# Start-up loads of the token-embedding weight and first patch tile split into chunks with their own semaphores; filler matmuls around the expert-phase token transposes raised

A Trainium2 kernel in raw Bass, reviewed for correctness before it was run.

## The reference

~~~python
import numpy as np
import jax
import jax.numpy as jnp
def _softmax(x, axis=-1):
    return jax.nn.softmax(x, axis=axis)
def _gelu(x):
    return jax.nn.gelu(x, approximate=True)
def _silu(x):
    return jax.nn.silu(x)
def _sigmoid(x):
    return jax.nn.sigmoid(x)
def _layernorm(x, axis=-1, eps=1e-05):
    m = jnp.mean(x, axis=axis, keepdims=True)
    v = jnp.var(x, axis=axis, keepdims=True)
    return (x - m) / jnp.sqrt(v + eps)
def _scatter_add(tgt, idx, src, axis=0):
    return tgt.at[idx].add(src)
def _segment_sum(src, seg, n):
    return jax.ops.segment_sum(src, seg, n)
kernel_name = 'mk_vit_tower_d1_tok_img768_r4_a71a41'
def setup_inputs(seed: int=0):
    np.random.seed(seed)
    _w = jnp.asarray
    def _rec_inputs():
        import jax
        import jax.numpy as jnp
        _rk = jax.random.key(seed)
        x = -0.00016672 + 0.999947 * jax.random.normal(jax.random.fold_in(_rk, 1), (32, 3, 96, 96), jnp.float32)
        return x
    x = _rec_inputs()
    def _L0_tok_setup():
        import jax, jax.numpy as jnp
        import numpy as np
        PH = PW = 16
        key = jax.random.key(seed)
        k1, k2, k3 = jax.random.split(key, 3)
        B, C, H, W_ = (64, 3, 96, 96)
        embed_dim = 192
        patch_dim = C * PH * PW
        x = jax.random.normal(k1, (B, C, H, W_), dtype=jnp.float32)
        W = jax.random.normal(k2, (embed_dim, patch_dim), dtype=jnp.float32) * 0.02
        b = jax.random.normal(k3, (embed_dim,), dtype=jnp.float32) * 0.02
        return {'x': x, 'W': W, 'b': b}
    _L0_tok_all = _L0_tok_setup()
    _L0_tok_in = {k: v for k, v in _L0_tok_all.items() if k in ('W', 'b')}
    del _L0_tok_all
    def _L0_attn_setup():
        import jax, jax.numpy as jnp
        import numpy as np
        EPS = 1e-05
        B, T, C = (8, 512, 192)
        H = 4 * C
        LAYER_ID, N_LAYER = (4, 12)
        def _ln(x, w, b):
            mu = x.mean(-1, keepdims=True)
            var = ((x - mu) ** 2).mean(-1, keepdims=True)
            return (x - mu) / jnp.sqrt(var + EPS) * w + b
        def _wkv_scan(w, k, v):
            a0 = jnp.zeros(k.shape[1:], k.dtype)
            b0 = jnp.zeros_like(a0)
            m0 = jnp.full_like(a0, -1e+38)
            def step(carry, kv):
                a, b, m = carry
                kt, vt = kv
                mm = jnp.maximum(m + w, kt)
                e1 = jnp.exp(m + w - mm)
                e2 = jnp.exp(kt - mm)
                return ((e1 * a + e2 * vt, e1 * b + e2, mm), (a, b, m))
            _, (A, Bd, M) = jax.lax.scan(step, (a0, b0, m0), (k, v))
            return (A, Bd, M)
        def bi_wkv(w, u, k, v):
            kt = jnp.swapaxes(k, 0, 1)
            vt = jnp.swapaxes(v, 0, 1)
            af, bf, mf = _wkv_scan(w, kt, vt)
            ab, bb, mb = _wkv_scan(w, kt[::-1], vt[::-1])
            ab, bb, mb = (ab[::-1], bb[::-1], mb[::-1])
            kk = kt + u
            M = jnp.maximum(jnp.maximum(mf, mb), kk)
            ef = jnp.exp(mf - M)
            eb = jnp.exp(mb - M)
            ec = jnp.exp(kk - M)
            y = (ef * af + eb * ab + ec * vt) / (ef * bf + eb * bb + ec)
            return jnp.swapaxes(y, 0, 1)
        key = jax.random.key(seed)
        ks = jax.random.split(key, 9)
        x = jax.random.normal(ks[0], (B, T, C), jnp.float32)
        r01 = LAYER_ID / (N_LAYER - 1)
        h = np.arange(C, dtype=np.float64)
        decay = (-5.0 + 8.0 * (h / (C - 1)) ** (0.7 + 1.3 * r01)).astype(np.float32)
        zigzag = ((np.arange(C) + 1) % 3 - 1).astype(np.float32) * 0.5
        first = (np.float32(np.log(0.3)) + zigzag).astype(np.float32)
        s = 0.02
        return {'x': x, 'ln1_w': jnp.ones((C,), jnp.float32), 'ln1_b': jnp.zeros((C,), jnp.float32), 'ln2_w': jnp.ones((C,), jnp.float32), 'ln2_b': jnp.zeros((C,), jnp.float32), 'decay': jnp.asarray(decay), 'first': jnp.asarray(first), 'Wk_a': s * jax.random.normal(ks[1], (C, C), jnp.float32), 'Wv_a': s * jax.random.normal(ks[2], (C, C), jnp.float32), 'Wr_a': s * jax.random.normal(ks[3], (C, C), jnp.float32), 'Wo_a': s * jax.random.normal(ks[4], (C, C), jnp.float32), 'Wk_f': s * jax.random.normal(ks[5], (H, C), jnp.float32), 'Wv_f': s * jax.random.normal(ks[6], (C, H), jnp.float32), 'Wr_f': s * jax.random.normal(ks[7], (C, C), jnp.float32)}
    _L0_attn_all = _L0_attn_setup()
    _L0_attn_in = {k: v for k, v in _L0_attn_all.items() if k in ('ln1_w', 'ln1_b', 'ln2_w', 'ln2_b', 'decay', 'first', 'Wk_a', 'Wv_a', 'Wr_a', 'Wo_a', 'Wk_f', 'Wv_f', 'Wr_f')}
    del _L0_attn_all
    def _L0_ffn_setup():
        import jax, jax.numpy as jnp
        import numpy as np
        B, N, D, H, E, HID, TOPK = (8, 197, 192, 12, 8, 768, 2)
        def _layernorm(x, w, b, eps=1e-05):
            mu = jnp.mean(x, axis=-1, keepdims=True)
            var = jnp.mean((x - mu) ** 2, axis=-1, keepdims=True)
            return (x - mu) * jax.lax.rsqrt(var + eps) * w + b
        key = jax.random.key(seed)
        ks = jax.random.split(key, 8)
        s = 0.02
        return {'x': jax.random.normal(ks[0], (B, N, D), jnp.float32), 'norm1_w': jnp.ones((D,), jnp.float32), 'norm1_b': jnp.zeros((D,), jnp.float32), 'qkv_w': jax.random.normal(ks[1], (3 * D, D), jnp.float32) * s, 'qkv_b': jnp.zeros((3 * D,), jnp.float32), 'proj_w': jax.random.normal(ks[2], (D, D), jnp.float32) * s, 'proj_b': jnp.zeros((D,), jnp.float32), 'norm2_w': jnp.ones((D,), jnp.float32), 'norm2_b': jnp.zeros((D,), jnp.float32), 'w_gate': jax.random.normal(ks[3], (D, E), jnp.float32) * s, 'W1': jax.random.normal(ks[4], (E, D, HID), jnp.float32) * s, 'b1': jnp.zeros((E, HID), jnp.float32), 'W2': jax.random.normal(ks[5], (E, HID, D), jnp.float32) * s, 'b2': jnp.zeros((E, D), jnp.float32)}
    _L0_ffn_all = _L0_ffn_setup()
    _L0_ffn_in = {k: v for k, v in _L0_ffn_all.items() if k in ('norm1_w', 'norm1_b', 'qkv_w', 'qkv_b', 'proj_w', 'proj_b', 'norm2_w', 'norm2_b', 'w_gate', 'W1', 'b1', 'W2', 'b2')}
    del _L0_ffn_all
    return {'x': x, 'L0_tok_W': _L0_tok_in['W'], 'L0_tok_b': _L0_tok_in['b'], 'L0_attn_ln1_w': _L0_attn_in['ln1_w'], 'L0_attn_ln1_b': _L0_attn_in['ln1_b'], 'L0_attn_ln2_w': _L0_attn_in['ln2_w'], 'L0_attn_ln2_b': _L0_attn_in['ln2_b'], 'L0_attn_decay': _L0_attn_in['decay'], 'L0_attn_first': _L0_attn_in['first'], 'L0_attn_Wk_a': _L0_attn_in['Wk_a'], 'L0_attn_Wv_a': _L0_attn_in['Wv_a'], 'L0_attn_Wr_a': _L0_attn_in['Wr_a'], 'L0_attn_Wo_a': _L0_attn_in['Wo_a'], 'L0_attn_Wk_f': _L0_attn_in['Wk_f'], 'L0_attn_Wv_f': _L0_attn_in['Wv_f'], 'L0_attn_Wr_f': _L0_attn_in['Wr_f'], 'L0_ffn_norm1_w': _L0_ffn_in['norm1_w'], 'L0_ffn_norm1_b': _L0_ffn_in['norm1_b'], 'L0_ffn_qkv_w': _L0_ffn_in['qkv_w'], 'L0_ffn_qkv_b': _L0_ffn_in['qkv_b'], 'L0_ffn_proj_w': _L0_ffn_in['proj_w'], 'L0_ffn_proj_b': _L0_ffn_in['proj_b'], 'L0_ffn_norm2_w': _L0_ffn_in['norm2_w'], 'L0_ffn_norm2_b': _L0_ffn_in['norm2_b'], 'L0_ffn_w_gate': _L0_ffn_in['w_gate'], 'L0_ffn_W1': _L0_ffn_in['W1'], 'L0_ffn_b1': _L0_ffn_in['b1'], 'L0_ffn_W2': _L0_ffn_in['W2'], 'L0_ffn_b2': _L0_ffn_in['b2']}
def reference(x, L0_tok_W, L0_tok_b, L0_attn_ln1_w, L0_attn_ln1_b, L0_attn_ln2_w, L0_attn_ln2_b, L0_attn_decay, L0_attn_first, L0_attn_Wk_a, L0_attn_Wv_a, L0_attn_Wr_a, L0_attn_Wo_a, L0_attn_Wk_f, L0_attn_Wv_f, L0_attn_Wr_f, L0_ffn_norm1_w, L0_ffn_norm1_b, L0_ffn_qkv_w, L0_ffn_qkv_b, L0_ffn_proj_w, L0_ffn_proj_b, L0_ffn_norm2_w, L0_ffn_norm2_b, L0_ffn_w_gate, L0_ffn_W1, L0_ffn_b1, L0_ffn_W2, L0_ffn_b2):
    import jax
    import jax.numpy as jnp
    def _L0_tok_ref(x, W, b):
        import jax, jax.numpy as jnp
        import numpy as np
        PH = PW = 16
        B, C, H, Wd = x.shape
        Hp, Wp = (H // PH, Wd // PW)
        patches = x.reshape(B, C, Hp, PH, Wp, PW)
        patches = patches.transpose(0, 2, 4, 1, 3, 5).reshape(B, Hp * Wp, C * PH * PW)
        return jnp.einsum('bnp,ep->bne', patches, W) + b
    def _L0_attn_ref(x, ln1_w, ln1_b, ln2_w, ln2_b, decay, first, Wk_a, Wv_a, Wr_a, Wo_a, Wk_f, Wv_f, Wr_f):
        import jax, jax.numpy as jnp
        import numpy as np
        EPS = 1e-05
        B, T, C = (8, 512, 192)
        H = 4 * C
        LAYER_ID, N_LAYER = (4, 12)
        def _ln(x, w, b):
            mu = x.mean(-1, keepdims=True)
            var = ((x - mu) ** 2).mean(-1, keepdims=True)
            return (x - mu) / jnp.sqrt(var + EPS) * w + b
        def _wkv_scan(w, k, v):
            a0 = jnp.zeros(k.shape[1:], k.dtype)
            b0 = jnp.zeros_like(a0)
            m0 = jnp.full_like(a0, -1e+38)
            def step(carry, kv):
                a, b, m = carry
                kt, vt = kv
                mm = jnp.maximum(m + w, kt)
                e1 = jnp.exp(m + w - mm)
                e2 = jnp.exp(kt - mm)
                return ((e1 * a + e2 * vt, e1 * b + e2, mm), (a, b, m))
            _, (A, Bd, M) = jax.lax.scan(step, (a0, b0, m0), (k, v))
            return (A, Bd, M)
        def bi_wkv(w, u, k, v):
            kt = jnp.swapaxes(k, 0, 1)
            vt = jnp.swapaxes(v, 0, 1)
            af, bf, mf = _wkv_scan(w, kt, vt)
            ab, bb, mb = _wkv_scan(w, kt[::-1], vt[::-1])
            ab, bb, mb = (ab[::-1], bb[::-1], mb[::-1])
            kk = kt + u
            M = jnp.maximum(jnp.maximum(mf, mb), kk)
            ef = jnp.exp(mf - M)
            eb = jnp.exp(mb - M)
            ec = jnp.exp(kk - M)
            y = (ef * af + eb * ab + ec * vt) / (ef * bf + eb * bb + ec)
            return jnp.swapaxes(y, 0, 1)
        Bn, Tn, Cn = x.shape
        h = _ln(x, ln1_w, ln1_b)
        k = h @ Wk_a.T
        v = h @ Wv_a.T
        sr = jax.nn.sigmoid(h @ Wr_a.T)
        y = bi_wkv(decay / Tn, first / Tn, k, v)
        x = x + sr * y @ Wo_a.T
        h = _ln(x, ln2_w, ln2_b)
        kf = jnp.square(jax.nn.relu(h @ Wk_f.T))
        x = x + jax.nn.sigmoid(h @ Wr_f.T) * (kf @ Wv_f.T)
        return x
    def _L0_ffn_ref(x, norm1_w, norm1_b, qkv_w, qkv_b, proj_w, proj_b, norm2_w, norm2_b, w_gate, W1, b1, W2, b2):
        import jax, jax.numpy as jnp
        import numpy as np
        B, N, D, H, E, HID, TOPK = (8, 197, 192, 12, 8, 768, 2)
        def _layernorm(x, w, b, eps=1e-05):
            mu = jnp.mean(x, axis=-1, keepdims=True)
            var = jnp.mean((x - mu) ** 2, axis=-1, keepdims=True)
            return (x - mu) * jax.lax.rsqrt(var + eps) * w + b
        Bx, Nx, C = x.shape
        hd = C // H
        scale = hd ** (-0.5)
        xn = _layernorm(x, norm1_w, norm1_b)
        qkv = (xn @ qkv_w.T + qkv_b).reshape(Bx, Nx, 3, H, hd).transpose(2, 0, 3, 1, 4)
        q, k, v = (qkv[0], qkv[1], qkv[2])
        attn = jax.nn.softmax(jnp.einsum('bhqd,bhkd->bhqk', q, k) * scale, axis=-1)
        o = jnp.einsum('bhqk,bhkd->bqhd', attn, v).reshape(Bx, Nx, C)
        x = x + (o @ proj_w.T + proj_b)
        xn2 = _layernorm(x, norm2_w, norm2_b).reshape(-1, C)
        T = xn2.shape[0]
        logits = xn2 @ w_gate
        top_vals, top_idx = jax.lax.top_k(logits, TOPK)
        gates = jax.nn.softmax(top_vals, axis=-1)
        gates_full = jnp.zeros((T, E), xn2.dtype).at[jnp.arange(T)[:, None], top_idx].add(gates)
        def body(acc, p):
            w1, bb1, w2, bb2, g = p
            h = jax.nn.gelu(xn2 @ w1 + bb1, approximate=False)
            return (acc + g[:, None] * (h @ w2 + bb2), None)
        moe_out, _ = jax.lax.scan(body, jnp.zeros_like(xn2), (W1, b1, W2, b2, gates_full.T))
        return x + moe_out.reshape(Bx, Nx, C)
    h = _L0_tok_ref(x, L0_tok_W, L0_tok_b)
    h = h + _L0_attn_ref(_layernorm(h, axis=-1), L0_attn_ln1_w, L0_attn_ln1_b, L0_attn_ln2_w, L0_attn_ln2_b, L0_attn_decay, L0_attn_first, L0_attn_Wk_a, L0_attn_Wv_a, L0_attn_Wr_a, L0_attn_Wo_a, L0_attn_Wk_f, L0_attn_Wv_f, L0_attn_Wr_f)
    h = h + _L0_ffn_ref(_layernorm(h, axis=-1), L0_ffn_norm1_w, L0_ffn_norm1_b, L0_ffn_qkv_w, L0_ffn_qkv_b, L0_ffn_proj_w, L0_ffn_proj_b, L0_ffn_norm2_w, L0_ffn_norm2_b, L0_ffn_w_gate, L0_ffn_W1, L0_ffn_b1, L0_ffn_W2, L0_ffn_b2)
    return h
_drawn_inputs = setup_inputs
def setup_inputs(seed=0):
    import zlib
    import numpy as np
    out = dict(_drawn_inputs(seed))
    spreads = {'L0_attn_ln1_w': (1.0, 0.6),
     'L0_attn_ln1_b': (0.0, 0.8),
     'L0_attn_ln2_w': (1.0, 0.6),
     'L0_attn_ln2_b': (0.0, 0.8),
     'L0_ffn_norm1_w': (1.0, 0.6),
     'L0_ffn_norm1_b': (0.0, 0.8),
     'L0_ffn_qkv_b': (0.0, 0.631),
     'L0_ffn_proj_b': (0.0, 0.581),
     'L0_ffn_norm2_w': (1.0, 0.6),
     'L0_ffn_norm2_b': (0.0, 2.0),
     'L0_ffn_b1': (0.0, 2.0),
     'L0_ffn_b2': (0.0, 0.815)}
    factors = {'L0_attn_decay': 8.0,
     'L0_attn_first': 31.191,
     'L0_attn_Wk_a': 8.0,
     'L0_attn_Wv_a': 8.0,
     'L0_attn_Wr_a': 8.0,
     'L0_attn_Wo_a': 8.0,
     'L0_attn_Wk_f': 3.219,
     'L0_attn_Wv_f': 2.953,
     'L0_attn_Wr_f': 8.0,
     'L0_ffn_qkv_w': 7.914,
     'L0_ffn_proj_w': 3.899,
     'L0_ffn_W1': 3.608}
    for name, (base, spread) in spreads.items():
        noise = np.random.default_rng([zlib.crc32(name.encode()), seed]).standard_normal(out[name].shape)
        drawn = base * np.exp(spread * noise) if base else spread * noise
        out[name] = jnp.asarray(drawn.astype(out[name].dtype))
    for name, factor in factors.items():
        out[name] = (out[name] * factor).astype(out[name].dtype)
    return out
~~~

## The kernel before

This version passed the check below.

Parts that the change does not touch are left out, as marked.

~~~python
from contextlib import ExitStack
import concourse.bass as bass
from concourse import mybir
F32 = mybir.dt.float32
I32 = mybir.dt.int32
U32 = mybir.dt.uint32
ALU = mybir.AluOpType
ACT = mybir.ActivationFunctionType
AX = mybir.AxisListType
B, NT, C = 32, 36, 192
TOK = B * NT
PD = 768
KP = PD // 128
G = 4
GI = B // G
GT = GI * NT
T = 128
TILES = TOK // T
C1 = C - 128
HID = 768
HB = HID // 128
NH, HD = 12, 16
HS = 3
NS = NH // HS
HW = HD + 1
SW = HS * HW
NR = C // 32
E = 8
MT = (2 * TOK + E * 127) // 128
FULL = 2 * TOK // 128
XW = 256 + E
EPS = 1e-5
FAR = -1e38
SPLIT = (0, 2, 4, 6, TILES)
BATCH = {"a": (0, 3, 5, 7, TILES), "2": SPLIT, "b": SPLIT, "g": SPLIT}
BT = 3
# ... lines 37 to 44 left out
def cuts(t, n):
    marks = sorted({T * t, T * t + T} | {x for x in range(0, TOK, n) if T * t < x < T * t + T})
    out = []
    for lo, hi in zip(marks, marks[1:]):
        a, b = lo - T * t, hi - T * t
        if a == 32 and b > 64:
            out += [(lo // n, 32, 64), (lo // n, 64, b)]
        else:
            out.append((lo // n, a, b))
    return out
WHOLE = 1.5 * 2.0 ** 30
WHOLE64 = 1.5 * 2.0 ** 29
CI = 16
IC = CI + CI // 2
PITCH = NT + 1
WL = IC * PITCH + 1
WS = WL + 1
WN = IC * NT
CONST = [("ident", 128), ("iota", 128), ("before", T), ("ones", T), ("head0", 8), ("head1", 4),
         ("slab", C), ("slot", MT + 1), ("token", TILES), ("spare", 1), ("keep", E * TILES),
         ("tile", TILES), ("power", 6)]
CHAN = ["ln1_w", "ln1_b", "ln2_w", "ln2_b", "n1_w", "n1_b", "n2_w", "n2_b", "decay", "first",
# ... lines 67 to 73 left out
CAT, CN = offsets(CONST)
VAT = {name: 2 * i for i, name in enumerate(CHAN)}
ORDER = """
tok:0 tok:1 tok:2 stats:a:0 apply:a:0 tok:3 tok:4 tok:5 turn:a:0 kvr:0:0 stats:a:1 apply:a:1 turn:a:1 kvr:0:1 wkv:0:0
wkv:0:1 kvr:1:0 wkv:0:2 kvr:1:1 sub:0:0 wexp:0:0 wexp:0:1 sub:0:1 wexp:0:2 wexp:0:3 wexp:0:4 wkv:0:3 tok:6 wkv:0:4
tok:7 tok:8 stats:a:2 stats:a:3 apply:a:2 apply:a:3 turn:a:2 turn:a:3 kvr:2:0 kvr:2:1 wexp:0:5 wkv:0:5 sum:0:0 wkv:0:6
sum:0:1 rc:0 wkv:0:7 kvr:0:2 kvr:0:3 wkv:1:0 wkv:1:1 wo:0 hx:0 wo:1 kvr:1:3 hx:1 sub:1:0 wexp:1:0 wexp:1:1 wkv:1:2
stats:2:0 kvr:1:2 sub:1:1 wkv:1:3 wexp:1:2 wexp:1:3 wexp:1:4 apply:2:0 turn:2:0 wkv:1:4 stats:2:1 kf:0:0 apply:2:1
kf:1:0 kf:2:0 kvr:2:2 kvr:2:3 wexp:1:5 wkv:1:5 sum:1:0 wkv:1:6 sum:1:1 rc:1 wkv:1:7 rv:0 rv:1 turn:2:1 wo:2 hx:2 ff:0
wo:3 hx:3 stats:2:2 stats:2:3 apply:2:2 apply:2:3 kf:0:1 kf:1:1 kf:2:1 turn:2:2 turn:2:3 stats:b:0 apply:b:0 turn:b:0
rv:2 rv:3 ff:1 kf:0:2 kf:1:2 kf:2:2 vt:0 stats:b:1 apply:b:1 turn:b:1 rv:4 qk:0 rv:5 spread:0:0 spread:1:0 kf:0:3
kf:1:3 kf:2:3 ff:2 stats:b:2 apply:b:2 turn:b:2 vl:0:0 vm:0:0 sc:0:0 sc:1:0 s:0 s:1 exp:0 exp:1 s:2 exp:2 s:3 s:4 s:5
exp:3 exp:4 rv:6 rv:7 exp:5 rv:8 ff:3 vt:1 pt:0 pt:1 vl:1:0 stats:b:3 qk:1 spread:1:1 spread:0:1 vt:2 apply:b:3
turn:b:3 pv:0 pv:1 pt:2 pt:3 ot:0 sc:0:1 s:6 sc:1:1 s:7 s:8 s:9 s:10 exp:6 exp:7 vm:1:0 qk:2 spread:1:2 s:11
spread:0:2 ot:1 pv:2 pv:3 vl:0:1 vl:1:1 exp:8 exp:9 exp:10 exp:11 vt:3 ot:2 sc:0:2 s:12 vm:0:1 vm:1:1 s:13 s:14 exp:12
exp:13 sc:1:2 s:15 s:16 s:17 pt:4 pt:5 qk:3 spread:0:3 ot:3 spread:1:3 pv:4 pv:5 pt:6 proj:0 stats:g:0 pt:7 ot:4 pv:6
ot:5 pv:7 vl:0:2 vl:1:2 apply:g:0 sc:0:3 s:18 exp:14 exp:15 exp:16 exp:17 s:19 s:20 s:21 vm:0:2 pt:8 pt:9 ot:6 ot:7
pv:8 exp:18 exp:19 exp:20 pv:9 proj:1 vm:1:2 exp:21 turn:g:0 sc:1:3 s:22 pt:10 stats:g:1 s:23 exp:22 vl:0:3 pt:11 ot:8
ot:9 exp:23 pv:10 pv:11 vl:1:3 logits:0 vm:0:3 ot:10 pt:12 apply:g:1 pt:13 base:0 proj:2 stats:g:2 ot:11 turn:g:1
vm:1:3 pv:12 pv:13 pt:14 pt:15 ot:12 ot:13 apply:g:2 pv:14 pv:15 turn:g:2 ot:14 ot:15 proj:3 stats:g:3 logits:1
logits:2 apply:g:3 base:1 base:2 base:3 turn:g:3 logits:3
"""
def schedule():
    return [tuple(int(x) if x.isdigit() and not (i == 1 and s[:5] in ("stats", "apply") or s[:4] == "turn" and i == 1) else x
                  for i, x in enumerate(s.split(":"))) for s in ORDER.split()]
FILL = "kvr:0:0=4 kvr:0:1=3 logits:2=3 turn:g:3=5 logits:3=3 rank=6 list=14 xt:0=5"
def fillers():
    return {s.split("=")[0]: int(s.split("=")[1]) for s in FILL.split()}
WKV_PARTS = 8
WARM = 4
TWICE = "2b"
ON_ACT = "a2 a3 20 21 22 23"
TOK_BY_ACT = range(5, TILES)
def kvr_blocks(w):
    return range(1) if w == 1 else range(2)
def kf_blocks(part):
    return range(2 * part, 2 * part + 2)
def jobs_of(step):
    kind, x = step[0], step[-1]
    if kind in ("tok", "rv"):
        return [(kind, x)]
    if kind == "turn":
        return [("turn", step[1], x, b) for b in range(2)]
    if kind == "sub":
        return [("sub", step[1], x, i) for i in range(3)]
    if kind == "sum":
        return [("sum", step[1], x, i) for i in range(3)]
    if kind == "kvr":
        return [("kvr", x, step[1], b) for b in kvr_blocks(step[1])]
    if kind == "wo":
        return [("wo", t) for t in tiles_of("2", x)]
# ... lines 125 to 134 left out
    if kind == "proj":
        return [("proj", t) for t in tiles_of("g", x)]
    if kind == "logits":
        return [("lg", x)]
    return []
def moe_jobs():
    out = [("b1",), ("rank",), ("list",)]
    out += [("xt", 0), ("xt", 1), ("h", 0, 0), ("h", 0, 1)]
    for j in range(MT):
        if j + 1 < MT:
            out += [("h", j + 1, 0), ("h", j + 1, 1)]
        if j + 2 < MT:
            out.append(("xt", j + 2))
        out.append(("y", j))
    return out
def build(nc, xp, chan, const, tokw, tokb, kvrw, wow, kfw, rfw, vfw, qkvw, projw, projb, gatew,
          w1a, w1b, w2, b2, out):
    STEPS = schedule()
    JOBS = [j for s in STEPS for j in jobs_of(s)] + moe_jobs()
    NBANK = 8
    PLACE = {j: (n % NBANK, n // NBANK) for n, j in enumerate(JOBS)}
    LNS = [s[1:] for s in STEPS if s[0] == "stats"]
    APPLIED = [s[1:] for s in STEPS if s[0] == "apply"]
    BY_ACT = [s for s in APPLIED if f"{s[0]}{s[1]}" in ON_ACT.split()]
    BY_DVE = [s for s in APPLIED if s not in BY_ACT]
    TURNED = [s[1:] for s in STEPS if s[0] == "turn"]
    assert LNS and len(set(JOBS)) == len(JOBS)
    ctx = ExitStack()
    with ctx:
        def sb(name, shape, dt=F32):
            return ctx.enter_context(nc.sbuf_tensor(name, shape, dt))
        def sem(name):
            return ctx.enter_context(nc.semaphore(name))
        ARENA = 2 * E * HID + E * HB * C
# ... lines 169 to 174 left out
        K, KU, V, ER = ([carve(WS) for _ in range(2)] for _ in range(4))
        W, MF, MB, E1F, E1B, E2F, E2B, EVF, EVB = (carve(WS) for _ in range(9))
        P3 = carve(3 * WN)
        Z = [carve(WN) for _ in range(2)]
        TOKW = carve(KP * C)
        WOWODD = carve(C)
# ... lines 181 to 184 left out
        W2 = arena[:, 2 * E * HID:ARENA].rearrange("p (e n) -> p e n", e=E)
        patch = sb("patch", [128, G * KP * GT])
        XP = patch[:, :].rearrange("p (n k t) -> p n k t", n=TILES, k=KP)
        KW = GI * 2 * NT
        SG = GI // 2 * NH * NT
        HALFP = 2 * KW + SG
        KE = [patch[:, HALFP * i:HALFP * i + 2 * KW].rearrange("p (b n) -> p b n", b=2) for i in range(2)]
        SS = [patch[:, HALFP * i + 2 * KW:HALFP * (i + 1)].rearrange("p (q n) -> p q n", q=GI // 2) for i in range(2)]
        ffn = sb("ffn", [128, HB * BT * T + BT * C + 2 * HID])
        KF = ffn[:, 0:HB * BT * T].rearrange("p (m t) -> p m t", m=HB)
        TH = ffn[:, HB * BT * T:HB * BT * T + BT * C].rearrange("p (t c) -> p t c", t=BT)
        KFW = ffn[:, HB * BT * T + BT * C:].rearrange("p (b n) -> p b n", b=2)
        KVRW = sb("kvrw", [128, 2, 3 * C])
        WOW = sb("wow", [128, 2, C])
        rvw = sb("rvw", [128, 2 * HID])
        RFW = rvw[:, 0:2 * C].rearrange("p (b n) -> p b n", b=2)
        VFW = rvw[:, 2 * C:2 * C + HB * C].rearrange("p (m n) -> p m n", m=HB)
        QKVW = sb("qkvw", [128, 2, 3 * C])
        PROJW = sb("projw", [128, 2, C])
        OT0 = KVRW[:, :, :].rearrange("p b n -> p (b n)")
        MINUS = sb("minus", [128, 128])
        GATEW = sb("gatew", [128, 2, E])
        CH = sb("chans", [128, 2 * len(CHAN)])
        WU = sb("wu", [128, 6])
        KB = sb("kb", [128, NH + 1])
        PAR = KB[:, 4:6]
        CO = sb("consts", [128, CN])
        TOKB = sb("tokb_s", [T, C])
        H = sb("h", [T, TILES, C])
        X = sb("x", [T, TILES, C])
        XH = sb("xh", [T, 2 * BT, C])
        HT = sb("ht", [128, 2, TOK])
        ST = sb("st", [T, TILES, 6])
        MV = sb("mv", [T, TILES, 2])
        VA = sb("va", [T, 2, TILES])
        RS = sb("rs", [T, 2, TILES])
        NB = {k: sb("nb_" + k, [T, 2, TILES]) for k in "a2bg"}
        SHIFT = sb("shift", [T, TILES])
        QT = sb("qt", [128, 2, 2, GT + 32])
        KT = sb("kt", [128, 2, GT])
        VT = sb("vt", [T, BT, NH, HW])
        vs_ = sb("vs", [128, GI * NS * SW])
        VS = vs_[0:HS * NT, :].rearrange("p (i c) -> p i c", i=GI)
        MX = sb("mx", [128, 2, GI])
        RI = sb("ri", [128, 2, NH])
        PT = sb("pt", [108, 2, 512])
        O = sb("o", [128, 2, C])
        OT1 = sb("ot1", [128, TOK])
        OT = (OT0, OT1)
        LG = sb("lg", [T, TILES, E])
        TOP = sb("top", [T, TILES, E])
        TIX = sb("tix", [T, TILES, E], U32)
        banks = ctx.enter_context(nc.psum_tensor("banks", [128, NBANK, 512], F32))
        names = ["chan", "const", "tokw", "tokb", "kvrw", "wow", "kfw", "rfw", "vfw", "qkvw", "projw",
                 "gatew", "b2", "w1a", "w1b", "b1", "w2"]
        loaded = {n: sem("loaded_" + n) for n in names}
        patch_loaded = [sem(f"patch_loaded{t}") for t in range(TILES)]
        bank_full = [sem(f"bank_full{b}") for b in range(NBANK)]
        bank_free = [sem(f"bank_free{b}") for b in range(NBANK)]
        cleared = sem("cleared")
        weights_cleared = sem("weights_cleared")
        dve_step = sem("dve_step")
        act_step = sem("act_step")
        pool_step = sem("pool_step")
        wu_ready = sem("wu_ready")
        var_ready = sem("var_ready")
        rstd_ready = sem("rstd_ready")
        xh_ready = sem("xh_ready")
        scan_ready = sem("scan_ready")
        minus_ready = sem("minus_ready")
        diff_ready = sem("diff_ready")
        exp_ready = sem("exp_ready")
        z_ready = sem("z_ready")
        r_ready = sem("r_ready")
        product_ready = sem("product_ready")
        seed_ready = sem("seed_ready")
        kf_ready = sem("kf_ready")
        th_ready = sem("th_ready")
        h_ready = sem("h_ready")
        kb_ready = sem("kb_ready")
        warm_ready = sem("warm_ready")
        v_stored = [sem(f"v_stored{g}") for g in range(G)]
# ... lines 267 to 306 left out
        def turned_(eng, kind, g):
            for b in range(2):
                taken(eng, ("turn", kind, g, b))
        def normalised(eng, step):
            if step in BY_ACT:
# ... lines 312 to 314 left out
        def xh_free(eng, kind, g):
            k = APPLIED.index((kind, g))
            earlier = [i for i in range(k) if APPLIED[i][1] % 2 == g % 2]
            if earlier:
                kk, gg = APPLIED[earlier[-1]]
                full(eng, ("turn", kk, gg, 1))
                if kk == "g":
                    eng.wait_ge(xh_stored[gg], 32)
# ... lines 323 to 349 left out
        def rcarve(n):
            rat[0] += n
            assert rat[0] <= G * KP * GT
            return patch[0:T, rat[0] - n:rat[0]]
        NC2 = 2 * TILES
        NACT = 8
        NDVE = (NC2 - NACT + 1) // 2
        ONEB = rcarve(NC2 * 64).rearrange("p (i b) -> p i b", b=64)
        RT, AA = (rcarve(NC2 * 2 * MT).rearrange("p (i a) -> p i a", a=2 * MT) for _ in range(2))
# ... lines 359 to 364 left out
        MK, TMP = (qcarve(2 * TILES * E)[0:T].rearrange("p (c e t) -> p c e t", c=2, e=E) for _ in range(2))
        M12, CUM, EXC, SF = (qcarve(TILES * E)[0:T] for _ in range(4))
        IXF, DD, TE, END, BASE, SL, AQ, BB = (qcarve(NC2)[0:T] for _ in range(8))
        TG = qcarve(NC2, "k")[0:T]
        HALF = qcarve(2 * MT, "k")[0:T]
        EJC = qcarve(MT * E, "k")[0:T].rearrange("p (j e) -> p j e", e=E)
        EJ = qcarve(MT, "k")[0:T]
        GF = rcarve(TILES * E).rearrange("p (t e) -> p t e", e=E)
        G1, G2 = (qcarve(TILES * E, "k")[0:T].rearrange("p (e t) -> p e t", e=E) for _ in range(2))
        assert MT <= 32 and 128 * 9 >= TOK
        fat = [0]
        def fcarve(n):
            fat[0] += n
            assert fat[0] <= ffn.shape[1]
            return ffn[:, fat[0] - n:fat[0]]
        XG = [vs_[:, XW * i:XW * (i + 1)] for i in range(3)]
        YG = [fcarve(C) for _ in range(2)]
        XT = [fcarve(256).rearrange("p (b t) -> p b t", b=2) for _ in range(2)]
        LST = fcarve(2 * MT)
        LT2 = fcarve(2 * MT).rearrange("p (a j) -> p a j", a=2)
        IG, IS, EJI = (fcarve(MT).bitcast(I32) for _ in range(3))
        USED = fcarve(1).bitcast(I32)
        HST = [fcarve(HID) for _ in range(2)]
        GB = OT0[:, 0:C]
        WE = [rvw[:, 0:HID + HID // 2 + HB], fcarve(HID + HID // 2 + HB)]
        v_dram = nc.dram_tensor("v_scratch", [TOK, NH * HW], F32).ap()
        xh_dram = nc.dram_tensor("xh_scratch", [TOK, XW], F32).ap()
        block = ctx.enter_context(nc.Block())
        @block.sync
        def _(sp):
            def load(name, dst, src):
                sp.dma_start(dst, src).then_inc(loaded[name], 16)
            load("tokw", TOKW, tokw)
            for t in range(TILES):
                sp.dma_start(XP[:, t], xp[t]).then_inc(patch_loaded[t], 16)
                if t == 0:
                    load("tokb", TOKB[:, :], tokb)
                    load("chan", CH[:, :], chan)
                if t == 1:
                    load("const", CO[:, :], const)
                if t == 3:
                    for b in range(2):
                        thirds = kvrw[:, b, :].rearrange("p (w c) -> p w c", w=3)
                        load("kvrw", KVRW[:, b, 0:3 * 128].rearrange("p (w c) -> p w c", w=3), thirds[:, :, 0:128])
                        load("kvrw", KVRW[:, b, 3 * 128:].rearrange("p (w c) -> p w c", w=3), thirds[:, :, 128:C])
            load("wow", WOW[:, 0, :], wow[:, 0, :])
            load("wow", WOW[0:C1, 1, :], wow[0:C1, 1, :])
            load("wow", WOWODD[C1:128, :], wow[C1:128, 1, :])
            load("kfw", KFW, kfw)
            load("rfw", RFW[:, 0, :], rfw[:, 0, :])
            load("rfw", RFW[0:C1, 1, :], rfw[0:C1, 1, :])
            load("vfw", VFW, vfw)
            for b in range(2):
                rows = 128 if b == 0 else C1
                thirds = qkvw[0:rows, b, :].rearrange("p (w c) -> p w c", w=3)
                load("qkvw", QKVW[0:rows, b, 0:256].rearrange("p (w c) -> p w c", w=2), thirds[:, 0:2, 0:128])
                load("qkvw", QKVW[0:rows, b, 256:384].rearrange("p (w c) -> p w c", w=2), thirds[:, 0:2, 128:C])
                load("qkvw", QKVW[0:rows, b, 384:], thirds[:, 2, :])
            load("qkvw", QKVW[C1:128, 1, 128:256], qkvw[C1:128, 1, C:C + 128])
            load("projw", PROJW[:, 0, :], projw[:, 0, :])
            load("projw", PROJW[0:C1, 1, :], projw[0:C1, 1, :])
            load("projw", PROJW[C1:C1 + 1, 1, :], projb[0:1, :])
            load("projw", PROJW[C1 + 1:128, 1, :], projw[C1 + 1:128, 1, :])
            load("gatew", GATEW[:, 0, :], gatew[:, 0, :])
            load("gatew", GATEW[0:C1, 1, :], gatew[0:C1, 1, :])
            wo_seen = n_experts = 0
            def experts(upto):
                nonlocal n_experts
                for e in range(n_experts, upto):
                    load("w1a", W1A[:, e, :], w1a[:, e, :])
                    for r in range(2):
                        load("w1b", W1B[C1 * r:C1 * (r + 1), e, :], w1b[0:C1, e, HID // 2 * r:HID // 2 * (r + 1)])
                    load("w2", W2[:, e, :], w2[:, e, :])
                if n_experts < E and upto == E:
                    load("b1", B1ROWS, w1b[C1, :, :].rearrange("e (m p) -> (e m) p", p=128))
                n_experts = upto
            for step in STEPS:
                kind, g = step[0], step[-1]
                if kind == "apply" and step[1] == "g":
                    normalised(sp, step[1:])
                    tiles = tiles_of("g", g)
                    rows = xh_dram[T * tiles[0]:T * tiles[-1] + T, :].rearrange("(t p) c -> p t c", p=T)
                    xh = XH[:, BT * (g % 2):BT * (g % 2) + len(tiles), :]
                    sp.dma_start(rows[:, :, 0:C], xh).then_inc(xh_stored[g], 16)
                    sp.dma_start(rows[:, :, C:256], xh[:, :, 128:C]).then_inc(xh_stored[g], 16)
                if kind == "vt":
                    sp.wait_ge(ones_set, 1)
                    tiles = tiles_of("b", g)
                    for t in tiles:
                        taken(sp, ("vt", t))
                    sp.dma_start(v_dram[T * tiles[0]:T * tiles[-1] + T, :].rearrange("(t p) c -> p t c", p=T),
                                 VT[:, 0:len(tiles), :, :].rearrange("p t h x -> p t (h x)")).then_inc(v_stored[g], 16)
                if kind == "vl":
                    half = step[1]
                    lo = GT * g + GT // 2 * half
                    for part in batches("b", lo, lo + GT // 2):
                        sp.wait_ge(v_stored[part], 16)
                    if g:
                        full(sp, ("pv", GI // 2 * (g - 1) + 2 * half + 1))
                    images = slice(4 * half, 4 * half + 4)
                    src = v_dram[GT * g:GT * (g + 1), :].rearrange("(i t) c -> t i c", t=NT)[:, images, :]
                    for h in range(HS):
                        sp.dma_start(VS[NT * h:NT * (h + 1), images, :], src).then_inc(v_loaded[2 * g + half], 16)
                    if half == 1:
                        experts(min(E, 4 + 2 * (g + 1)))
                if kind == "wo":
                    wo_seen += 1
                    if wo_seen == G:
                        full(sp, ("wo", TILES - 1))
                        full(sp, ("wo", TILES // 2))
                        experts(4)
                if kind == "pt" and g == 3 * (GI // 2) + 1:
                    full(sp, step)
                    load("b2", B2, b2[0:E, :].partition_broadcast(128))
            sp.wait_ge(gates_ready, 1)
            sp.dma_start(xh_dram[:, 256:XW].rearrange("(t p) e -> p t e", p=T), GF).then_inc(gates_stored, 16)
            sp.wait_ge(h_done, TILES)
            sp.dma_start(out[0:TOK, :].rearrange("(t p) c -> p t c", p=T), H[:, :, :]).then_inc(base_stored, 16)
            sp.wait_ge(index_ready, 1)
            sp.dma_start(out[TOK:TOK + 128, :], O[:, 0, :]).then_inc(base_stored, 16)
            sp.wait_ge(base_stored, 32)
            n_used = used(sp)
            def landed(a):
                if a >= MT:
                    sp.wait_ge(scattered, 16 * MT)
                    return
                with sp.If(n_used > a):
                    landed(a + 2)
                with sp.Else():
                    sp.wait_ge(scattered, 16 * a)
            landed(FULL)
        @block.gpsimd
        def _(pool):
# ... lines 498 to 519 left out
            pool.memset(VT[:, :, :, HD:HW], 1.0).then_inc(ones_set, 1)
            pool.wait_ge(loaded["const"], 16)
            pool.tensor_scalar(MINUS[:, :], const_("ident"), -1.0, 0.0, ALU.mult, ALU.add).then_inc(minus_ready, 1)
            nstat = 0
# ... lines 524 to 545 left out
            def gather(j):
                if j >= 3:
                    full(pool, ("xt", j - 3))
                    pool.wait_ge(gate_taken, j - 2)
                pool.indirect_dma_start(XG[j % 3], None, xh_dram[:, :],
# ... lines 551 to 585 left out
        def _(act):
            ch = Chain(act, act_step)
            A = act.activation
            act.wait_ge(loaded["chan"], 16)
            A(KB[:, NH:NH + 1], CH[:, 0:1], ACT.Tanh)
            act.wait_ge(cleared, 1)
            affine = {"a": ("ln1_w", "ln1_b"), "2": ("ln2_w", "ln2_b"), "b": ("n1_w", "n1_b"), "g": ("n2_w", "n2_b")}
            for step in STEPS:
                kind, g = step[0], step[-1]
                if kind == "apply" and step[1:] in BY_ACT:
                    act.wait_ge(nb_ready, APPLIED.index(step[1:]) + 1)
                    xh_free(act, step[1], g)
# ... lines 598 to 813 left out
        def _(dve):
            ch = Chain(dve, dve_step)
            TTR, TS, STT, CP, RED = dve.tensor_tensor, dve.tensor_scalar, dve.scalar_tensor_tensor, dve.tensor_copy, dve.tensor_reduce
            dve.memset(O[:, :, :], 0.0).then_inc(warm_ready, 1)
            dve.wait_ge(loaded["chan"], 16)
            dve.wait_ge(cleared, 1)
            ch.step(TS(WU[:, 0:4], CH[:, VAT["decay"]:VAT["decay"] + 4], 1.0 / NT, None, ALU.mult))
# ... lines 821 to 824 left out
            dve.sem_inc(wu_ready, 1)
            dve.wait_ge(loaded["const"], 16)
            ch.step(RED(PAR, const_("head0").rearrange("p (h e) -> p e h", e=2), AX.X, ALU.add))
            for b in range(2):
                TS(KB[:, 2 * b:2 * b + 2], PAR, CH[:, VAT["k_b"] + b:VAT["k_b"] + b + 1], None, ALU.mult).then_inc(kb_ready, 1)
            half = HALF.rearrange("p (a j) -> p a j", a=2)
            for a in range(2):
                ch.then(TS(half[:, a, :], const_("slot", T)[:, 0:MT], 64.0 * a, None, ALU.add))
            dve.wait_ge(loaded["tokb"], 16)
            def tok(t):
                ps = full(dve, ("tok", t))
# ... lines 836 to 962 left out
            def score(n):
                gg, r = divmod(n, NR)
                ps = full(dve, ("s", n))[:, 0:GI * NT].rearrange("p (h k) -> p h k", h=GI)
                ch.step(RED(MX[:, n % 2, :], ps, AX.X, ALU.max))
                if r == 0 and gg >= 2:
                    full(dve, ("pt", GI // 2 * (gg - 1) - 1))
                e = SS[gg % 2][:, :, 2 * NT * r:2 * NT * (r + 1)].rearrange("p q (h k) -> p q h k", h=2)
# ... lines 970 to 984 left out
            def base(g):
                sl = slice_of("g", g)
                ch.step(TTR(SHIFT[:, sl], NB["a"][:, 0, sl], NB["b"][:, 0, sl], ALU.add))
                for t in tiles_of("g", g):
                    STT(H[:, t, :], H[:, t, :], SHIFT[:, t:t + 1], X[:, t, :], ALU.add, ALU.add).then_inc(h_done, 1)
            def logits(g):
                tiles = tiles_of("g", g)
                ps = full(dve, ("lg", g))[0:T, 0:len(tiles) * E].rearrange("p (t e) -> p t e", e=E)
# ... lines 993 to 1000 left out
            for step in STEPS:
                kind, x = step[0], step[-1]
                if kind == "tok" and x not in TOK_BY_ACT:
                    tok(x)
                elif kind == "stats":
# ... lines 1006 to 1024 left out
                elif kind == "proj":
                    proj(x)
                elif kind == "logits":
                    logits(x)
            def te(x):
                return x.rearrange("p (t e) -> p t e", e=E)
# ... lines 1031 to 1043 left out
            taken(dve, ("b1",))
            ps = full(dve, ("rank",))
            ch.step(TS(TE[:, 0:E], ps[0:T, T:T + E], 63.5, WHOLE, ALU.add, ALU.add))
            ch.step(TS(TE[:, 0:E], TE[:, 0:E], WHOLE, None, ALU.subtract))
            ch.step(dve.tensor_tensor_scan(END[:, 0:E], const_("ones", T)[:, 0:E], TE[:, 0:E], 0.0, ALU.mult, ALU.add))
            ch.step(TTR(BASE[:, 0:E], END[:, 0:E], TE[:, 0:E], ALU.subtract))
            et = lambda x: x.rearrange("p (e t) -> p e t", e=E)
            freed(TTR(et(SF), et(ps[0:T, 0:TILES * E]), bc(BASE[:, 0:E].unsqueeze(2), [T, E, TILES]), ALU.add), ("rank",))
            taken(dve, ("rank",))
            ch.step(TTR(TMP, MK, bc(et(SF).unsqueeze(1), [T, 2, E, TILES]), ALU.mult))
            ch.step(RED(SL.rearrange("p (c t) -> p c t", c=2), TMP.rearrange("p c e t -> p c t e"), AX.X, ALU.add))
# ... lines 1055 to 1082 left out
            ch.then(dve.memset(O[:, 0, :], 0.0))
            ps = full(dve, ("list",))
            TS(IG[:, :], ps[:, 0:MT], -1.0, 0.0, ALU.add, ALU.max).then_inc(list_ready, 1)
            freed(CP(LST[:, 0:MT], ps[:, 0:MT]), ("list",))
            taken(dve, ("list",))
            ch.step(TS(LT2[:, 1, :], LST[:, 0:MT], 0.0, const_("spare"), ALU.is_equal, ALU.mult))
            ch.step(STT(IS[:, :], LST[:, 0:MT], -1.0, LT2[:, 1, :], ALU.add, ALU.add))
            dve.sem_inc(index_ready, 1)
            full(dve, ("rv", TILES - 1))
            dve.wait_ge(loaded["w1a"], 16 * E)
            dve.wait_ge(loaded["w1b"], 32 * E)
            weights(0)
            weights(1)
# ... lines 1096 to 1099 left out
            for j in range(2):
                take_gate(j)
            dve.wait_ge(loaded["b2"], 16)
            def gated(j):
                if j + 2 < MT:
# ... lines 1105 to 1118 left out
            n_used = used(dve)
            def rest(a):
                if a < MT:
                    with dve.If(n_used > a):
                        for j in pair(a):
                            if j + 1 < MT:
                                take_gate(j + 1)
                            gated(j)
                        rest(a + 2)
            rest(FULL)
        @block.tensor
        def _(pe):
            ident = const_("ident")
            mm = pe.matmul
            def begin(job):
                b, n = PLACE[job]
                if n:
                    pe.wait_ge(bank_free[b], n)
                return banks[:, b, :]
            def end(ins, job):
                ins.then_inc(bank_full[PLACE[job][0]], 1)
            pe.wait_ge(warm_ready, 1)
            for _ in range(WARM):
                mm(banks[:, NBANK - 1, 0:2 * C], O[:, 0, 0:128], O[:, :, :].rearrange("p b c -> p (b c)"), start=True, stop=True)
            pe.wait_ge(loaded["tokw"], 16)
            tw = TOKW.rearrange("p (k c) -> p k c", k=KP)
            def over_channels(dst, moving, stationary):
                mm(dst, stationary[0], moving[0], start=True, stop=False)
                return mm(dst, stationary[1], moving[1], start=False, stop=True)
            def side_by_side(dst, moving, stationary, jobs):
                for ps, st in zip(dst, stationary):
                    mm(ps, st[0], moving[0], start=True, stop=False)
                for i, (ps, st, job) in enumerate(zip(dst, stationary, jobs)):
                    r = slice(C1 * i, C1 * (i + 1))
                    end(mm(ps, st[1][r], moving[1][r], start=False, stop=True), job)
            def w_(wt, lo, hi):
                return wt[:, 0, lo:hi], wt[:, 1, lo:hi]
            def h_(lo, hi):
                return HT[:, 0, lo:hi], HT[:, 1, lo:hi]
            filler = fillers()
            def keep_busy(ps, *step):
                for _ in range(filler.get(":".join(str(x) for x in step), 0)):
                    mm(ps[:, 0:C], ident, CO[:, 0:C], start=True, stop=True)
            seen = set()
            def need(*ns):
                for n in ns:
                    if n not in seen:
                        pe.wait_ge(loaded[n], 16 * {"kvrw": 4, "wow": 3, "qkvw": 7, "projw": 4, "rfw": 2, "gatew": 2}.get(n, 1))
                        seen.add(n)
            for step in STEPS:
                kind, g = step[0], step[-1]
                if kind == "tok":
                    pe.wait_ge(patch_loaded[g], 16)
                    ps = begin(("tok", g))
                    for k in range(KP):
                        ins = mm(ps[0:T, 0:C], XP[:, g, k, :], tw[:, k, :], start=(k == 0), stop=(k == KP - 1 and g not in TOK_BY_ACT))
                    if g in TOK_BY_ACT:
                        need("const", "tokb")
                        ins = mm(ps[0:T, 0:C], const_("ones", 1), TOKB[0:1, :], start=False, stop=True)
                    end(ins, ("tok", g))
                elif kind == "turn":
                    need("const")
                    for b in range(2):
                        job = ("turn", step[1], g, b)
                        ps = begin(job)
                        if b == 0:
                            keep_busy(ps, *step)
                            normalised(pe, step[1:])
                        rows = 128 if b == 0 else C1
                        for i in range(len(tiles_of(step[1], g))):
                            ins = pe.transpose(ps[0:rows, T * i:T * (i + 1)], XH[:, BT * (g % 2) + i, 128 * b:128 * b + rows], ident[0:T, 0:T])
                        end(ins, job)
                elif kind == "kvr":
                    if "kvrw" not in seen:
                        pe.wait_ge(weights_cleared, 1)
                    need("kvrw")
                    for w in step[1:2]:
                        for b in kvr_blocks(w):
                            ps = begin(("kvr", g, w, b))
                            if b == 0:
                                keep_busy(ps, *step)
                                for part in batches("a", GT * g, GT * (g + 1)):
                                    turned_(pe, "a", part)
                            at = 128 * w if b == 0 else 3 * 128 + C1 * (w // 2)
                            end(over_channels(ps[:, 0:GT], h_(GT * g, GT * (g + 1)), w_(KVRW, at, at + 128)), ("kvr", g, w, b))
                elif kind == "sub":
                    c, w = step[1:]
# ... lines 1206 to 1226 left out
                elif kind == "wo":
                    need("wow")
                    for t in tiles_of("2", g):
                        ps = begin(("wo", t))
# ... lines 1231 to 1238 left out
                elif kind == "kf":
                    need("kfw", "rfw", "vfw")
                    pe.wait_ge(weights_cleared, 2)
                    turned_(pe, "2", g)
# ... lines 1243 to 1259 left out
                elif kind == "qk":
                    need("qkvw")
                    jobs = [("q", g), ("k", g)]
                    ps = [begin(job)[:, 0:GT] for job in jobs]
# ... lines 1264 to 1285 left out
                elif kind == "vt":
                    need("qkvw")
                    turned_(pe, "b", g)
                    for t in tiles_of("b", g):
# ... lines 1290 to 1319 left out
                elif kind == "proj":
                    need("projw")
                    for i, t in enumerate(tiles_of("g", g)):
                        ps = begin(("proj", t))
# ... lines 1324 to 1327 left out
                        end(over_channels(ps[0:T, 0:C], w_(PROJW, 0, C), [o[:, T * t:T * (t + 1)] for o in OT]), ("proj", t))
                elif kind == "logits":
                    need("gatew")
                    ps = begin(("lg", g))
# ... lines 1332 to 1335 left out
                    end(ins, ("lg", g))
            pe.wait_ge(loaded["b1"], 16)
            ps = begin(("b1",))
            end(pe.transpose(ps[:, 0:E * HB], B1ROWS, ident[0:E * HB, 0:E * HB]), ("b1",))
            ps = begin(("rank",))
            keep_busy(ps, "rank")
            pe.wait_ge(mask_ready, 1)
            mm(ps[0:T, 0:TILES * E], const_("before", T), M12[:, :], start=True, stop=False)
            pe.wait_ge(mask_ready, 2)
            mm(ps[0:T, 0:TILES * E], const_("ones", T), EXC[:, :], start=False, stop=True)
            end(mm(ps[0:T, T:T + E], const_("ones", T), CUM.rearrange("p (e t) -> p e t", e=E)[:, :, TILES - 1], start=True, stop=True), ("rank",))
            ps = begin(("list",))
            keep_busy(ps, "list")
            for i in range(NC2):
                if i == 0:
# ... lines 1351 to 1357 left out
                for a in range(2):
                    ins = mm(ps[64 * a:64 * a + 64, 0:MT], ONEB[:, i, :], RT[:, i, MT * a:MT * (a + 1)], start=(i == 0), stop=(i == NC2 - 1))
            end(ins, ("list",))
            for n, k in (("w1a", 1), ("w1b", 2), ("w2", 1)):
                pe.wait_ge(loaded[n], 16 * k * E)
            def tile_expert(j):
                return pe.value_load(EJI[0:1, j:j + 1], min_val=0, max_val=E - 1)
            def turn_tokens(j):
                ps = begin(("xt", j))
                keep_busy(ps, "xt", j)
                pe.wait_ge(gathered[j % 3], 16 * (j // 3 + 1))
                pe.transpose(ps[:, 0:128], XG[j % 3][:, 0:128], ident)
                end(pe.transpose(ps[:, 128:256], XG[j % 3][:, 128:256], ident), ("xt", j))
            def up(j):
                taken(pe, ("xt", j))
                if j == 0:
                    pe.wait_ge(index_ready, 1)
# ... lines 1375 to 1422 left out
EXPS = ("e2f", "e1f", "e2b", "e1b", "p", "r")
# ... lines 1424 to 1427 left out
def kernel(**inputs):
# ... lines 1429 to 1452 left out
    arrays = {
# ... lines 1454 to 1461 left out
        "b2": np.tile(a["L0_ffn_b2"], (TILES, 1)),
# ... lines 1463 to 1465 left out
    for name, v in arrays.items():
        data["in_" + name] = np.ascontiguousarray(v)
        args[name] = nc.dram_tensor("in_" + name, v.shape, F32, kind="ExternalInput").ap()
    args["out"] = nc.dram_tensor("out_0", (TOK + 128, C), F32, kind="ExternalOutput").ap()
# ... lines 1470 to 1473 left out
~~~

## The change

The first token-embedding tile should start as soon as its first two contraction blocks are on chip, instead of waiting for the whole `TOKW` and the whole of patch tile 0. Weight and patch are loaded in three pairs of k blocks. Each pair signals its own `first_loaded` semaphore, and TensorE waits for a pair just before the matmuls that use it. In the expert phase, more filler matmuls run before the first token transposes, and some now run before the second, so that the PE clock stays warm while the gathers are in flight.

~~~diff
--- before.py
+++ after.py
@@ -95,9 +95,9 @@
 """
 def schedule():
     return [tuple(int(x) if x.isdigit() and not (i == 1 and s[:5] in ("stats", "apply") or s[:4] == "turn" and i == 1) else x
                   for i, x in enumerate(s.split(":"))) for s in ORDER.split()]
-FILL = "kvr:0:0=4 kvr:0:1=3 logits:2=3 turn:g:3=5 logits:3=3 rank=6 list=14 xt:0=5"
+FILL = "kvr:0:0=4 kvr:0:1=3 logits:2=3 turn:g:3=5 logits:3=3 rank=6 list=14 xt:0=11 xt:1=3"
 def fillers():
     return {s.split("=")[0]: int(s.split("=")[1]) for s in FILL.split()}
 WKV_PARTS = 8
 WARM = 4
@@ -234,12 +234,13 @@
         LG = sb("lg", [T, TILES, E])
         TOP = sb("top", [T, TILES, E])
         TIX = sb("tix", [T, TILES, E], U32)
         banks = ctx.enter_context(nc.psum_tensor("banks", [128, NBANK, 512], F32))
-        names = ["chan", "const", "tokw", "tokb", "kvrw", "wow", "kfw", "rfw", "vfw", "qkvw", "projw",
+        names = ["chan", "const", "tokb", "kvrw", "wow", "kfw", "rfw", "vfw", "qkvw", "projw",
                  "gatew", "b2", "w1a", "w1b", "b1", "w2"]
         loaded = {n: sem("loaded_" + n) for n in names}
         patch_loaded = [sem(f"patch_loaded{t}") for t in range(TILES)]
+        first_loaded = [sem(f"first_loaded{i}") for i in range(KP // 2)]
         bank_full = [sem(f"bank_full{b}") for b in range(NBANK)]
         bank_free = [sem(f"bank_free{b}") for b in range(NBANK)]
         cleared = sem("cleared")
         weights_cleared = sem("weights_cleared")
@@ -393,11 +394,14 @@
         @block.sync
         def _(sp):
             def load(name, dst, src):
                 sp.dma_start(dst, src).then_inc(loaded[name], 16)
-            load("tokw", TOKW, tokw)
+            for k in range(0, KP, 2):
+                sp.dma_start(TOKW[:, C * k:C * (k + 2)], tokw[:, C * k:C * (k + 2)]).then_inc(first_loaded[k // 2], 16)
+                sp.dma_start(XP[:, 0, k:k + 2, :], xp[0, :, k:k + 2, :]).then_inc(first_loaded[k // 2], 16)
             for t in range(TILES):
-                sp.dma_start(XP[:, t], xp[t]).then_inc(patch_loaded[t], 16)
+                if t:
+                    sp.dma_start(XP[:, t], xp[t]).then_inc(patch_loaded[t], 16)
                 if t == 0:
                     load("tokb", TOKB[:, :], tokb)
                     load("chan", CH[:, :], chan)
                 if t == 1:
@@ -1139,9 +1143,8 @@
                 ins.then_inc(bank_full[PLACE[job][0]], 1)
             pe.wait_ge(warm_ready, 1)
             for _ in range(WARM):
                 mm(banks[:, NBANK - 1, 0:2 * C], O[:, 0, 0:128], O[:, :, :].rearrange("p b c -> p (b c)"), start=True, stop=True)
-            pe.wait_ge(loaded["tokw"], 16)
             tw = TOKW.rearrange("p (k c) -> p k c", k=KP)
             def over_channels(dst, moving, stationary):
                 mm(dst, stationary[0], moving[0], start=True, stop=False)
                 return mm(dst, stationary[1], moving[1], start=False, stop=True)
@@ -1167,11 +1170,14 @@
                         seen.add(n)
             for step in STEPS:
                 kind, g = step[0], step[-1]
                 if kind == "tok":
-                    pe.wait_ge(patch_loaded[g], 16)
+                    if g:
+                        pe.wait_ge(patch_loaded[g], 16)
                     ps = begin(("tok", g))
                     for k in range(KP):
+                        if g == 0 and k % 2 == 0:
+                            pe.wait_ge(first_loaded[k // 2], 32)
                         ins = mm(ps[0:T, 0:C], XP[:, g, k, :], tw[:, k, :], start=(k == 0), stop=(k == KP - 1 and g not in TOK_BY_ACT))
                     if g in TOK_BY_ACT:
                         need("const", "tokb")
                         ins = mm(ps[0:T, 0:C], const_("ones", 1), TOKB[0:1, :], start=False, stop=True)
~~~

## The check

The check is the build for the chip, then a run in the instruction-level simulator with its race detector on. The run must end, and the outputs must be finite and agree with the reference within bounds. The ways it can end:

A. it passes
B. a data race: two accesses to the same memory (SBUF, PSUM or DRAM) that nothing orders, a PSUM bank conflict among them
C. a semaphore race: a wait that different increments can meet, or an increment or clear that is not ordered with a wait and can change what the wait sees
D. deadlock or hang: instructions wait on each other for ever, whether the build finds the cycle, the simulator stops, or the run times out
E. NaN or inf turns up in an output or on the way
F. wrong values: finite, but they differ from the reference by more than the check allows
G. a read of memory that was never written or still holds another tile's data, or an access out of bounds
H. the build refuses the kernel: no space, an operand or instruction that the hardware rules do not allow, or a check of the builder such as low-precision accumulation
I. the chip stops the program with an error

## The review, before the run

**Start-up semaphores.** `for k in range(0, KP, 2)` with `KP = 6` gives k = 0, 2, 4. `first_loaded` has `KP // 2 = 3` entries. Each entry receives exactly two DMA increments of 16, one from the `TOKW` slice and one from the `XP` slice. PE waits with `pe.wait_ge(first_loaded[k // 2], 32)`, which is the full total. The Trainium skill's DMA page warns that an intermediate value of a shared semaphore does not say which transfer has landed. Here 32 needs all of both transfers, so no other mix of increments can meet the wait. The kernel already does the same with four DMAs on `kvrw`.

**Coverage.** The weight slices are columns 0:384, 384:768 and 768:1152, and `KP * C` is 1152. The patch slices are k 0:2, 2:4 and 4:6. Matmul k reads `tw[:, k, :]` (columns 192k to 192k+192) and `XP[:, 0, k, :]`. Both belong to pair k // 2, whose wait runs at the even k, so the odd k is covered too.

**Later tiles.** The global `pe.wait_ge(loaded["tokw"], 16)` is gone. Tiles 1 to 8 read all of `TOKW`, but PE is in order and `tok:0` is the first step, so all three pairs have been waited for by then. Tiles 1 to 8 keep their `patch_loaded[g]` increment under `if t:` and their wait under `if g:`. `patch_loaded[0]` is now neither raised nor waited for in the visible code.

**Reuse of the memory.** By the carve sizes `TOKW` sits at about arena column 19450, inside the `W2` rows of experts 6 and 7, which `experts()` loads later. SP first runs `full(sp, ("wo", TILES - 1))`. PE signals that after its `first_loaded` waits and after the tok matmuls, so both the old DMA writes and the reads are ordered. `patch` is reused as `KE`/`SS` much later, behind PE results that follow `tok:0`. The ordering through PE is the same as before with different semaphore names.

**Waiting inside an accumulation group.** `tok:0` now stalls between matmuls of one group. No other matmul enters bank 0 in between, `start` is only at k = 0, and `end` comes after k = 5. The rank job already waits on `mask_ready` in the middle of its group. DVE reads only after `bank_full`.

**Filler.** The key `xt:1` matches `":".join(...)` of `("xt", 1)`. The fillers write `ps[:, 0:192]` after `begin`, and the two transposes then overwrite columns 0:256. For `xt:1` the junk is now written before the `gathered` wait, so the bank must already be free.

Counting jobs from the end gives lg1, lg2, turn g:3 (two), lg3, b1, rank, list, xt0, xt1. With eight banks, xt0 follows lg1 and xt1 follows lg2. Both logits jobs are evacuated on DVE before logits 3, and PE has since waited on `mask_ready`, which comes later still. `begin` also waits on `bank_free`. The filler inputs `ident` and `CO[:, 0:C]` are loaded constants that the `xt:0` filler already read at that stage.

**Build rules.** `TOKW` is a two-dimensional carve and was loaded from `tokw` whole. The code elsewhere matches DMA shapes with care (`"p t h x -> p t (h x)"`), so `tokw` should be [128, 1152] and `xp` [9, 128, 6, 128]. The new slices fit those shapes and have contiguous last dimensions. The semaphore total rises by two.

**Numerics.** The same products accumulate in the same order.

**Least trusted.** The omitted parts deserve the least trust. A leftover `loaded["tokw"]` there would be a KeyError at build, a leftover wait on `patch_loaded[0]` would hang, and the host shapes of `tokw` and `xp` are not visible. No visible line suggests any of these: PE is the only natural consumer of both loads.

Chances: A 0.92, B 0.015, C 0.01, D 0.02, E 0.003, F 0.007, G 0.005, H 0.017, I 0.003.

Forecast: A

## The result

The version passed the check.

## An earlier try

An earlier version of this change failed with a semaphore race:

~~~text
SemaphoreRace: PE (I-4392) waits for semaphore $102 loaded_tokw >= 16, which can be met by SP (I-52) (incremented it to 16) and also by SP (I-56) (incremented it to 48): on hardware the wait may pass after either.
~~~

From that version to this one:

~~~diff
--- before.py
+++ after.py
@@ -229,22 +229,23 @@
         RI = sb("ri", [128, 2, NH])
         PT = sb("pt", [108, 2, 512])
         O = sb("o", [128, 2, C])
         OT1 = sb("ot1", [128, TOK])
         OT = (OT0, OT1)
         LG = sb("lg", [T, TILES, E])
         TOP = sb("top", [T, TILES, E])
         TIX = sb("tix", [T, TILES, E], U32)
         banks = ctx.enter_context(nc.psum_tensor("banks", [128, NBANK, 512], F32))
-        names = ["chan", "const", "tokw", "tokb", "kvrw", "wow", "kfw", "rfw", "vfw", "qkvw", "projw",
+        names = ["chan", "const", "tokb", "kvrw", "wow", "kfw", "rfw", "vfw", "qkvw", "projw",
                  "gatew", "b2", "w1a", "w1b", "b1", "w2"]
         loaded = {n: sem("loaded_" + n) for n in names}
         patch_loaded = [sem(f"patch_loaded{t}") for t in range(TILES)]
+        first_loaded = [sem(f"first_loaded{i}") for i in range(KP // 2)]
         bank_full = [sem(f"bank_full{b}") for b in range(NBANK)]
         bank_free = [sem(f"bank_free{b}") for b in range(NBANK)]
         cleared = sem("cleared")
         weights_cleared = sem("weights_cleared")
         dve_step = sem("dve_step")
         act_step = sem("act_step")
         pool_step = sem("pool_step")
         wu_ready = sem("wu_ready")
         var_ready = sem("var_ready")
@@ -389,20 +390,20 @@
         WE = [rvw[:, 0:HID + HID // 2 + HB], fcarve(HID + HID // 2 + HB)]
         v_dram = nc.dram_tensor("v_scratch", [TOK, NH * HW], F32).ap()
         xh_dram = nc.dram_tensor("xh_scratch", [TOK, XW], F32).ap()
         block = ctx.enter_context(nc.Block())
         @block.sync
         def _(sp):
             def load(name, dst, src):
                 sp.dma_start(dst, src).then_inc(loaded[name], 16)
             for k in range(0, KP, 2):
-                load("tokw", TOKW[:, C * k:C * (k + 2)], tokw[:, C * k:C * (k + 2)])
-                sp.dma_start(XP[:, 0, k:k + 2, :], xp[0, :, k:k + 2, :]).then_inc(patch_loaded[0], 16)
+                sp.dma_start(TOKW[:, C * k:C * (k + 2)], tokw[:, C * k:C * (k + 2)]).then_inc(first_loaded[k // 2], 16)
+                sp.dma_start(XP[:, 0, k:k + 2, :], xp[0, :, k:k + 2, :]).then_inc(first_loaded[k // 2], 16)
             for t in range(TILES):
                 if t:
                     sp.dma_start(XP[:, t], xp[t]).then_inc(patch_loaded[t], 16)
                 if t == 0:
                     load("tokb", TOKB[:, :], tokb)
                     load("chan", CH[:, :], chan)
                 if t == 1:
                     load("const", CO[:, :], const)
                 if t == 3:
@@ -1169,20 +1170,19 @@
                         seen.add(n)
             for step in STEPS:
                 kind, g = step[0], step[-1]
                 if kind == "tok":
                     if g:
                         pe.wait_ge(patch_loaded[g], 16)
                     ps = begin(("tok", g))
                     for k in range(KP):
                         if g == 0 and k % 2 == 0:
-                            pe.wait_ge(loaded["tokw"], 8 * k + 16)
-                            pe.wait_ge(patch_loaded[0], 8 * k + 16)
+                            pe.wait_ge(first_loaded[k // 2], 32)
                         ins = mm(ps[0:T, 0:C], XP[:, g, k, :], tw[:, k, :], start=(k == 0), stop=(k == KP - 1 and g not in TOK_BY_ACT))
                     if g in TOK_BY_ACT:
                         need("const", "tokb")
                         ins = mm(ps[0:T, 0:C], const_("ones", 1), TOKB[0:1, :], start=False, stop=True)
                     end(ins, ("tok", g))
                 elif kind == "turn":
                     need("const")
                     for b in range(2):
                         job = ("turn", step[1], g, b)
~~~

## Which parts matter

Each of these was run through the same check:

- the change without its part at lines 1171 to 1174 (from `pe.wait_ge(patch_loaded[g], 16)`) of the kernel before: deadlocked ("DeadlockException: Deadlock detected! / simulate(): machine quiescent with 58 timeline(s) still parked — deadlock: /   core 0 I-1650: parked on SemWait { wait: SyncWait { sync_type: semaphore, id: 128, ant_name: Some("bank_full0"), wait_mode: sem_ge_imm, wait_value: Some(1), wait_reg: None }, receive_overhead_ns: 7 }")

## Why

The risky part is the new start-up handshake. Three pairs of transfers are issued by `for k in range(0, KP, 2)` (k = 0, 2, 4), all of which may be in flight together. TensorE may start on the first pair before the others have landed.

**One semaphore per pair, waited for at its total.** `first_loaded[k // 2]` gets 16 from the `TOKW` slice and 16 from the `XP` slice, and nothing else. `pe.wait_ge(first_loaded[k // 2], 32)` therefore needs both transfers in full, in whichever order they finish. The even-k wait also covers the odd k after it, because each slice spans two k blocks.

**The earlier try decides this point.** It put all three weight slices on `loaded["tokw"]` and the three patch slices on `patch_loaded[0]`, and waited for `8 * k + 16`, that is 16, 32 and 48. The tool refused it: the wait for `loaded_tokw >= 16` "can be met by SP (I-52) (incremented it to 16) and also by SP (I-56) (incremented it to 48)". A count of 16 does not say which slice has landed, so the matmuls for k = 0 and 1 could have started on bytes still in flight. The Trainium skill's DMA page gives the same rule: completion is not in order, and it asks for one semaphore per in-flight slot, not one per stream. Here the two transfers of a pair can share one because the wait is for their total. The repair changed only the semaphores and waits; the slices are the same. The message names only `loaded_tokw`. The waits on `patch_loaded[0]` had the same form, but no run shows them reported by themselves.

**Both ends had to move together.** SP now skips tile 0 under `if t:`, so nothing visible raises `patch_loaded[0]`. PE skips its wait under `if g:`. With the PE part put back as before, PE reaches `pe.wait_ge(patch_loaded[0], 16)` first in `tok:0`, ahead of `begin`, the matmuls and `end`. No visible DMA raises that semaphore.

The job `("tok", 0)` is job 0, so it is the first fill of bank 0. `end` never raises `bank_full0` to 1, and its consumers stay parked. The printed deadlock shows one such waiter, I-1650 on `bank_full0` for 1. The PE wait behind it is not in the quoted part and is read from the code.

**Later tiles.** Removing `pe.wait_ge(loaded["tokw"], 16)` is safe because `tok:0` is the first step. PE runs in order, and it has passed all three waits before tile 1 reads `tw`.

**A stall inside one group.** The k = 2 and k = 4 waits fall between matmuls of one accumulation group. PE issues nothing else in between, `start` is set only at k = 0, and `end` follows the last matmul, so DVE cannot read early. The same products are added in the same order.

**Fillers.** They run after `begin`, so the bank has been released. They write columns 0 to 191, and the two transposes then overwrite columns 0 to 255. A filler placed ahead of `begin` could write a bank that another engine still reads (not run).

**Not settled.** No run leaves out the filler change or lowers a single `first_loaded` wait. Nothing shown measures time, so the intended gain is not demonstrated.

## On a chip

A simulator pass does not show that `tok:0` really starts earlier, or that 11 and 3 fillers keep the PE clock up while the gathers land. The skill's TensorE page says the activity window is free-running, so the number of matmuls at the slow clock varies from run to run, and the effect of the filler counts has to be measured on a chip.

## The review in hindsight

The review was right. The deciding step was counting each `first_loaded` entry: exactly two increments of 16, and a wait for 32, "which is the full total", so "no other mix of increments can meet the wait". That is the property the earlier try lacked when it waited for 16 on a semaphore that rose to 48.

The review also paired `if t:` with `if g:` and noted that `patch_loaded[0]` is neither raised nor waited for. The run with the PE part left out agrees with that pairing: with the old PE lines back, the kernel deadlocks.

One step is weaker than it reads. The claim that `mask_ready` comes after the logits evacuation rests on lines left out. It is not needed, because `begin` itself waits on `bank_free`.

## What to carry to other kernels

When one load is split so that a consumer can start on the first piece, count the increments on each semaphore. A wait below the total of several transfers in flight can be met by the wrong one, so give each piece its own semaphore and wait for its full total. When an increment moves to a new semaphore, find every wait on the old one: a single wait left behind that nothing raises any more parks its engine and what depends on it.
